# Gated recurrent layer, causal attention and top-two mixture of four experts

A Trainium2 kernel in Tile, and a series of changes to it. Each change is traced through the code, then its result is given.

`first_half` walks eight blocks of 128 time steps: `project` normalizes and projects a block, `recur` runs the 128-step tanh recurrence, `mix` gates and normalizes it, and for each of four batches `qkv`, `attend` and `gate_in` follow. `attend` finds each head's row maximum in a first score pass, folds it negated into a spare query channel, and sums the exponentials against `v_all`, whose extra column of ones gives the denominator. `second_half` runs the four experts on every block with weights from `gate`, adds them to columns `M:` of `y` and normalizes. The Tensor engine fills PSUM, the Vector and Scalar engines evacuate it, GpSimd does SBUF-only arithmetic, and intermediate blocks pass through DRAM tiles. Tiles of one tag share a pool's slots, and the scheduler derives waits from recorded reads and writes.

## The inputs

The reference program's inputs, by name, type and shape:

~~~text
L0_attn_x: float32 [4, 1024, 256]
L0_attn_W_state: float32 [256, 256]
L0_attn_b_state: float32 [256]
L0_attn_W_gate: float32 [256, 256]
L0_attn_b_gate: float32 [256]
L0_ffn_n1_w: float32 [256]
L0_ffn_n2_w: float32 [256]
L0_ffn_wq: float32 [256, 256]
L0_ffn_wk: float32 [256, 256]
L0_ffn_wv: float32 [256, 256]
L0_ffn_wo: float32 [256, 256]
L0_ffn_qn_w: float32 [16]
L0_ffn_kn_w: float32 [16]
L0_ffn_gate_w: float32 [4, 256]
L0_ffn_e0_up: float32 [512, 256]
L0_ffn_e0_down: float32 [256, 512]
L0_ffn_e1_w1: float32 [512, 256]
L0_ffn_e1_w2: float32 [512, 256]
L0_ffn_e1_down: float32 [256, 512]
L0_ffn_e2_l1: float32 [512, 256]
L0_ffn_e2_l2: float32 [512, 512]
L0_ffn_e2_l3: float32 [512, 512]
L0_ffn_e2_l4: float32 [256, 512]
L0_ffn_e3_down: float32 [256, 256]
L0_ffn_e3_up: float32 [512, 256]
L0_ffn_e3_out: float32 [256, 512]
~~~

## The kernel

This version passes the check below.

~~~python
from contextlib import ExitStack
import concourse.bass as bass
import concourse.tile as tile
from concourse import mybir
from concourse.masks import make_identity
from concourse._compat import with_exitstack
F32 = mybir.dt.float32
U32 = mybir.dt.uint32
AF = mybir.ActivationFunctionType
ALU = mybir.AluOpType
AX = mybir.AxisListType
PSUM = bass.MemoryType.PSUM
DRAM = bass.MemoryType.DRAM
P = 128
B, T, C = 4, 1024, 256
NCC = C // P
NI = T // P
H, HD = 16, 16
NHC = 4
NT = B * NI
M = 64
CO = C - M
E = 4
HID = 512
NHID = HID // P
LN_EPS = 1e-5
RMS_EPS = 1.1920929e-07
FMAX = 3.4028234663852886e38
NEG = -3.0e38
@with_exitstack
def kernel_body(
    ctx: ExitStack,
    tc: tile.TileContext,
    x: bass.AP,
    w_sg: bass.AP,
    vecs: bass.AP,
    w_qk: bass.AP,
    w_v: bass.AP,
    w_o: bass.AP,
    w_gate: bass.AP,
    e0_up: bass.AP,
    e0_down: bass.AP,
    e1_w1: bass.AP,
    e1_w2: bass.AP,
    e1_down: bass.AP,
    e2_l1: bass.AP,
    e2_l2: bass.AP,
    e2_l3: bass.AP,
    e2_l4: bass.AP,
    e3_down: bass.AP,
    e3_up: bass.AP,
    e3_out: bass.AP,
    out: bass.AP,
):
    nc = tc.nc
    const = ctx.enter_context(tc.tile_pool(name="const", bufs=1))
    stat = ctx.enter_context(tc.tile_pool(name="stat", bufs=4))
    dram = ctx.enter_context(tc.tile_pool(name="dram", bufs=1, space=DRAM))
    x1_d = [dram.tile([P, B, C], F32, name=f"x1_d{i}") for i in range(NI)]
    x2_d = [dram.tile([P, B, C], F32, name=f"x2_d{i}") for i in range(NI)]
    xfT_d = [dram.tile([P, NCC, B * P], F32, name=f"xfT_d{i}") for i in range(NI)]
    ident = const.tile([P, P], F32, name="ident")
    make_identity(nc, ident)
    mhalf = const.tile([P, 2 * H], F32, name="mhalf")
    nc.gpsimd.memset(mhalf, -0.5)
    vec = const.tile([P, 10], F32, name="vec")
    nc.sync.dma_start(vec, vecs)
    n1_w, n2_w = vec[:, 0:2], vec[:, 2:4]
    b_s = vec[:, 4:6]
    qn_w, kn_w = vec[:, 8:9], vec[:, 9:10]
    hb_g = const.tile([P, NCC], F32, name="hb_g")
    nc.vector.tensor_scalar_mul(hb_g, vec[:, 6:8], 0.5)
    wts = const.tile([P, NT, E], F32, name="wts")
    def rsqrt(var, eps, tag):
        n = var.shape[1]
        r = stat.tile([P, n], F32, tag=tag, name=tag)
        nc.gpsimd.tensor_scalar(r, var, eps, None, ALU.add)
        nc.gpsimd.tensor_tensor(r, r, mhalf[:, :n], ALU.pow)
        return r
    def moments(tiles, tag):
        mv = stat.tile([P, len(tiles), 2], F32, tag=tag, name=tag)
        for n, t in enumerate(tiles):
            st6 = stat.tile([P, 6], F32, tag="st6", name="st6")
            nc.vector.bn_stats(st6, t)
            nc.vector.bn_aggr(mv[:, n, :], st6)
        return mv
    first_half(
        tc, stat, rsqrt, moments, ident, mhalf, hb_g, wts,
        x, w_sg, w_qk, w_v, w_o, w_gate, x1_d, x2_d, xfT_d,
        n1_w, n2_w, b_s, qn_w, kn_w,
    )
    second_half(
        tc, stat, rsqrt, moments, wts,
        e0_up, e0_down, e1_w1, e1_w2, e1_down, e2_l1, e2_l2, e2_l3, e2_l4,
        e3_down, e3_up, e3_out, x1_d, x2_d, xfT_d, out,
    )
@with_exitstack
def first_half(
    ctx, tc, stat, rsqrt, moments, ident, mhalf, hb_g, wts,
    x, w_sg, w_qk, w_v, w_o, w_gate, x1_d, x2_d, xfT_d,
    n1_w, n2_w, b_s, qn_w, kn_w,
):
    nc = tc.nc
    wp = ctx.enter_context(tc.tile_pool(name="wp", bufs=1))
    cp = ctx.enter_context(tc.tile_pool(name="cp", bufs=2))
    tp = ctx.enter_context(tc.tile_pool(name="tp", bufs=2))
    ps_m = ctx.enter_context(tc.tile_pool(name="ps_m", bufs=3, space=PSUM))
    ps_s = ctx.enter_context(tc.tile_pool(name="ps_s", bufs=2, space=PSUM))
    ps_a = ctx.enter_context(tc.tile_pool(name="ps_a", bufs=1, space=PSUM))
    def load(ap, shape, name, eng):
        t = wp.tile(shape, F32, name=name)
        eng.dma_start(t, ap.rearrange("(k p) n -> p k n", p=P))
        return t
    wsg = load(w_sg, [P, NCC, 2 * C], "wsg", nc.scalar)
    wqk = load(w_qk, [P, NCC, 2 * C], "wqk", nc.scalar)
    wv = load(w_v, [P, NCC, C], "wv", nc.scalar)
    wo = load(w_o, [P, NCC, CO], "wo", nc.scalar)
    wg = load(w_gate, [P, NCC, E], "wg", nc.scalar)
    mask = wp.tile([P, 4 * P], F32, name="mask")
    nc.gpsimd.memset(mask, 0.0)
    nc.gpsimd.affine_select(
        out=mask[:, 3 * P :], in_=mask[:, 3 * P :], pattern=[[-1, P]],
        compare_op=ALU.is_ge, fill=NEG, base=0, channel_multiplier=1,
    )
    low = wp.tile([P, E, E], F32, name="low")
    nlow = wp.tile([P, E, E], F32, name="nlow")
    nc.gpsimd.memset(low, 0.0)
    nc.gpsimd.memset(nlow, 1.0)
    for e in range(1, E):
        nc.gpsimd.memset(low[:, e, :e], 1.0)
        nc.gpsimd.memset(nlow[:, e, :e], 0.0)
    kT = wp.tile([P, NHC, B, T], F32, name="kT")
    v_all = wp.tile([P, B, NI, H, HD + 1], F32, name="v_all")
    nc.gpsimd.memset(
        v_all.rearrange("p b i h d -> p (b i h) d")[:, :, HD : HD + 1], 1.0
    )
    qk_pads = []
    for n in range(2):
        t = wp.tile([P, 2, H, 32], F32, name=f"qk_pad{n}")
        nc.gpsimd.memset(t, 0.0)
        nc.gpsimd.memset(t[:, 1, :, HD : HD + 1], 1.0)
        qk_pads.append(t)
    def project(i):
        x_c = cp.tile([P, B, C], F32, tag="x_c", name=f"x_c{i}")
        nc.sync.dma_start(x_c, x[:, i * P : (i + 1) * P, :].rearrange("b p c -> p b c"))
        mv = moments([x_c[:, b, :] for b in range(B)], "mv0")
        r = rsqrt(mv[:, :, 1], LN_EPS, "r0")
        lnT = cp.tile([P, NCC, B, P], F32, tag="lnT", name=f"lnT{i}", bufs=1)
        for b2 in range(B // 2):
            pt = ps_m.tile([P, 4, P], F32, tag="m", name="pt")
            for bb in range(2):
                b = 2 * b2 + bb
                ln = tp.tile([P, C], F32, tag="ln", name="ln")
                nc.vector.tensor_scalar(
                    ln, x_c[:, b, :], mv[:, b, 0:1], r[:, b : b + 1],
                    ALU.subtract, ALU.mult,
                )
                for cc in range(NCC):
                    nc.tensor.transpose(
                        pt[:, 2 * cc + bb, :], ln[:, cc * P : (cc + 1) * P], ident
                    )
            nc.scalar.copy(
                lnT[:, :, 2 * b2 : 2 * b2 + 2, :],
                pt.rearrange("p (k b) t -> p k b t", k=NCC),
            )
        st = cp.tile([P, NCC * B, P], F32, tag="st", name=f"st{i}")
        g = cp.tile([P, NCC * B, P], F32, tag="g", name=f"g{i}")
        for half in range(2):
            for dc in range(NCC):
                pp = ps_m.tile([P, B * P], F32, tag="m", name="pp")
                for cc in range(NCC):
                    nc.tensor.matmul(
                        pp,
                        lhsT=wsg[:, cc, half * C + dc * P : half * C + (dc + 1) * P],
                        rhs=lnT[:, cc].rearrange("p b t -> p (b t)"),
                        start=(cc == 0),
                        stop=(cc == NCC - 1),
                    )
                to = (g if half else st)[:, dc * B : (dc + 1) * B, :]
                to = to.rearrange("p b t -> p (b t)")
                if half:
                    nc.scalar.activation(
                        to, pp, AF.Tanh, bias=hb_g[:, dc : dc + 1], scale=0.5
                    )
                else:
                    nc.vector.tensor_scalar(to, pp, b_s[:, dc : dc + 1], None, ALU.add)
        return x_c, st, g
    def recur(st, prev):
        with tc.high_priority():
            for t in range(P):
                if prev is None:
                    nc.scalar.activation(st[:, :, t], st[:, :, t], AF.Tanh)
                else:
                    s = tp.tile([P, NCC * B], F32, tag="s", name="s")
                    nc.vector.tensor_tensor(s, st[:, :, t], prev, ALU.add)
                    nc.scalar.activation(st[:, :, t], s, AF.Tanh)
                prev = st[:, :, t]
        return prev
    def mix(i, x_c, st, g):
        nc.vector.scalar_tensor_tensor(g, g, 1.0, st, ALU.add, ALU.mult)
        pu = ps_s.tile([P, B, C], F32, tag="s", name="pu")
        for b in range(B):
            for cc in range(NCC):
                nc.tensor.transpose(
                    pu[:, b, cc * P : (cc + 1) * P], g[:, cc * B + b, :], ident
                )
        mv = moments([pu[:, b, :] for b in range(B)], "mv1")
        r = rsqrt(mv[:, :, 1], 4.0 * LN_EPS, "r1")
        x1 = cp.tile([P, B, C], F32, tag="x1", name=f"x1_{i}", bufs=1)
        for b in range(B):
            nc.vector.tensor_scalar(
                x1[:, b, :], pu[:, b, :], mv[:, b, 0:1], r[:, b : b + 1],
                ALU.subtract, ALU.mult,
            )
            nc.gpsimd.tensor_tensor(x1[:, b, :], x1[:, b, :], x_c[:, b, :], ALU.add)
        nc.sync.dma_start(x1_d[i], x1)
        mv2 = moments([x1[:, b, :] for b in range(B)], "mv2")
        r2 = rsqrt(mv2[:, :, 1], LN_EPS, "r2")
        ms = stat.tile([P, B], F32, tag="ms", name="ms")
        nc.gpsimd.tensor_tensor(ms, mv2[:, :, 1], r2, ALU.mult)
        nc.gpsimd.tensor_tensor(ms, ms, r2, ALU.mult)
        r3 = rsqrt(ms, RMS_EPS, "r3")
        xn = cp.tile([P, B, C], F32, tag="xn", name=f"xn{i}")
        for b in range(B):
            nc.vector.tensor_scalar(
                xn[:, b, :], x1[:, b, :], mv2[:, b, 0:1], r2[:, b : b + 1],
                ALU.subtract, ALU.mult,
            )
        return xn, r3
    def scaled_T(src, w, tag):
        pt = ps_m.tile([P, NCC, P], F32, tag="m", name="pt")
        for cc in range(NCC):
            nc.tensor.transpose(pt[:, cc, :], src[:, cc * P : (cc + 1) * P], ident)
        t = tp.tile([P, NCC, P], F32, tag=tag, name=tag)
        nc.scalar.activation(t[:, 0, :], pt[:, 0, :], AF.Copy, scale=w[:, 0:1])
        nc.vector.tensor_scalar(t[:, 1, :], pt[:, 1, :], w[:, 1:2], None, ALU.mult)
        return t
    def qkv(i, b, xn, r3):
        h = tp.tile([P, C], F32, tag="h", name="h")
        nc.gpsimd.tensor_scalar(h, xn[:, b, :], r3[:, b : b + 1], None, ALU.mult)
        hT = scaled_T(h, n1_w, "hT")
        pqk = ps_m.tile([P, 2 * H, HD], F32, tag="m", name="pqk")
        for cc in range(NCC):
            nc.tensor.matmul(
                pqk.rearrange("p h d -> p (h d)"), lhsT=hT[:, cc, :], rhs=wqk[:, cc, :],
                start=(cc == 0), stop=(cc == NCC - 1),
            )
        pv = ps_m.tile([P, H, HD], F32, tag="m", name="pv")
        for cc in range(NCC):
            nc.tensor.matmul(
                pv.rearrange("p h d -> p (h d)"), lhsT=hT[:, cc, :], rhs=wv[:, cc, :],
                start=(cc == 0), stop=(cc == NCC - 1),
            )
        nc.scalar.copy(v_all[:, b, i, :, 0:HD], pv)
        sq = tp.tile([P, 2 * H, HD], F32, tag="sq", name="sq", bufs=1)
        nc.scalar.activation(sq, pqk, AF.Square)
        ss = stat.tile([P, 2 * H], F32, tag="ss", name="ss")
        nc.vector.tensor_reduce(ss, sq, AX.X, ALU.add)
        rq = stat.tile([P, 2 * H], F32, tag="rq", name="rq")
        nc.gpsimd.tensor_scalar(rq[:, :H], ss[:, :H], HD * RMS_EPS, None, ALU.add)
        nc.gpsimd.tensor_scalar(
            rq[:, H:], ss[:, H:], 1.0 / HD, RMS_EPS, ALU.mult, ALU.add
        )
        nc.gpsimd.tensor_tensor(rq, rq, mhalf, ALU.pow)
        pad = qk_pads[b % 2]
        nc.vector.tensor_tensor(
            pad.rearrange("p s h d -> p (s h) d")[:, :, 0:HD],
            pqk,
            rq.unsqueeze(2).to_broadcast([P, 2 * H, HD]),
            ALU.mult,
        )
        pk = ps_m.tile([P, NHC, P], F32, tag="m", name="pk")
        heads_T(pk, pad, 1)
        nc.scalar.activation(
            kT[:, :, b, i * P : (i + 1) * P], pk, AF.Copy, scale=kn_w
        )
        pq = ps_m.tile([P, NHC, P], F32, tag="m", name="pq")
        heads_T(pq, pad, 0)
        qT = tp.tile([P, NHC, P], F32, tag="qT", name="qT")
        nc.vector.tensor_scalar(qT, pq, qn_w, None, ALU.mult)
        return pad, qT
    def heads_T(to, pad, side):
        flat = pad.rearrange("p s h d -> p s (h d)")
        for hc in range(NHC):
            nc.tensor.transpose(to[:, hc, :], flat[:, side, hc * P : (hc + 1) * P], ident)
    def attend(i, b, xn, pad, qT):
        last0 = (i // 4) * 4
        w = (i + 1 - last0) * P
        mx = stat.tile([P, H], F32, tag="mx", name="mx")
        for hp in range(H // 2):
            hc = hp // 2
            slots = [32 * ((2 * hp + n) % 4) for n in range(2)]
            before = None
            if last0:
                s0 = ps_s.tile([P, 2, 4 * P], F32, tag="s", name="s0")
                for n, o in enumerate(slots):
                    nc.tensor.matmul(
                        s0[:, n, :], lhsT=qT[o : o + HD, hc, :],
                        rhs=kT[o : o + HD, hc, b, 0 : 4 * P], start=True, stop=True,
                    )
                before = stat.tile([P, 2], F32, tag="before", name="before")
                nc.vector.tensor_reduce(before, s0, AX.X, ALU.max)
            s1 = ps_s.tile([P, 2, 4 * P], F32, tag="s", name="s1")
            for n, o in enumerate(slots):
                nc.tensor.matmul(
                    s1[:, n, :w], lhsT=qT[o : o + HD, hc, :],
                    rhs=kT[o : o + HD, hc, b, last0 * P : (i + 1) * P],
                    start=True, stop=True,
                )
            for n in range(2):
                masked = tp.tile([P, 4 * P], F32, tag="masked", name="masked", bufs=1)
                nc.vector.tensor_tensor_reduce(
                    out=masked[:, :w], in0=s1[:, n, :w], in1=mask[:, 4 * P - w :],
                    scale=1.0,
                    scalar=before[:, n : n + 1] if last0 else -FMAX,
                    op0=ALU.add, op1=ALU.max,
                    accum_out=mx[:, 2 * hp + n : 2 * hp + n + 1],
                )
        nc.vector.tensor_scalar(
            pad[:, 0, :, HD : HD + 1], mx.unsqueeze(2), -1.0, None, ALU.mult
        )
        pq = ps_m.tile([P, NHC, P], F32, tag="m", name="pq")
        heads_T(pq, pad, 0)
        qm = tp.tile([P, NHC, P], F32, tag="qm", name="qm")
        nc.scalar.activation(qm, pq, AF.Copy, scale=qn_w)
        av = ps_a.tile([P, H, HD + 1], F32, tag="av", name="av")
        for hp in range(H // 2):
            hc = hp // 2
            slots = [32 * ((2 * hp + n) % 4) for n in range(2)]
            ex = []
            for k0 in range(0, i + 1, 4):
                nk = min(4, i + 1 - k0)
                sT = ps_s.tile([P, 2, 4 * P], F32, tag="s", name="sT")
                for kk in range(nk):
                    for n, o in enumerate(slots):
                        nc.tensor.matmul(
                            sT[:, n, kk * P : (kk + 1) * P],
                            lhsT=kT[o : o + 32, hc, b, (k0 + kk) * P : (k0 + kk + 1) * P],
                            rhs=qm[o : o + 32, hc, :],
                            start=True, stop=True,
                        )
                e = tp.tile([P, 2, 4 * P], F32, tag="ex", name="ex", bufs=3)
                nc.scalar.activation(e[:, :, : nk * P], sT[:, :, : nk * P], AF.Exp)
                if k0 + nk == i + 1:
                    diag = e[:, :, (nk - 1) * P : nk * P]
                    nc.gpsimd.affine_select(
                        out=diag, in_=diag, pattern=[[0, 2], [1, P]],
                        compare_op=ALU.is_ge, fill=0.0, base=0, channel_multiplier=-1,
                    )
                ex.append(e)
            for n in range(2):
                for kb in range(i + 1):
                    nc.tensor.matmul(
                        av[:, 2 * hp + n, :],
                        lhsT=ex[kb // 4][:, n, (kb % 4) * P : (kb % 4 + 1) * P],
                        rhs=v_all[:, b, kb, 2 * hp + n, :],
                        start=(kb == 0), stop=(kb == i),
                    )
        rs = stat.tile([P, H, 1], F32, tag="rs", name="rs")
        nc.vector.reciprocal(rs, av[:, :, HD : HD + 1])
        ao = tp.tile([P, H, HD], F32, tag="ao", name="ao")
        nc.vector.tensor_tensor(
            ao, av[:, :, 0:HD], rs.to_broadcast([P, H, HD]), ALU.mult
        )
        pt = ps_m.tile([P, NCC, P], F32, tag="m", name="pt")
        aof = ao.rearrange("p h d -> p (h d)")
        for cc in range(NCC):
            nc.tensor.transpose(pt[:, cc, :], aof[:, cc * P : (cc + 1) * P], ident)
        aoT = tp.tile([P, NCC, P], F32, tag="aoT", name="aoT")
        nc.scalar.copy(aoT, pt)
        po = ps_m.tile([P, CO], F32, tag="m", name="po")
        for cc in range(NCC):
            nc.tensor.matmul(
                po, lhsT=aoT[:, cc, :], rhs=wo[:, cc, :],
                start=(cc == 0), stop=(cc == NCC - 1),
            )
        nc.vector.tensor_tensor(xn[:, b, M:], po, xn[:, b, M:], ALU.add)
    def gate_in(i, b, xn, lg):
        junk = tp.tile([P, C], F32, tag="junk", name="junk", bufs=1)
        ss = stat.tile([P, 1], F32, tag="ss2", name="ss2")
        nc.scalar.activation(junk, xn[:, b, :], AF.Square, accum_out=ss)
        ms = stat.tile([P, 1], F32, tag="ms2", name="ms2")
        nc.gpsimd.tensor_scalar(ms, ss, 1.0 / C, None, ALU.mult)
        r = rsqrt(ms, RMS_EPS, "r4")
        xf = tp.tile([P, C], F32, tag="xf", name="xf")
        nc.gpsimd.tensor_scalar(xf, xn[:, b, :], r, None, ALU.mult)
        xfT = scaled_T(xf, n2_w, "xfT")
        nc.sync.dma_start(xfT_d[i][:, :, b * P : (b + 1) * P], xfT)
        pl = ps_m.tile([P, E], F32, tag="m", name="pl")
        for cc in range(NCC):
            nc.tensor.matmul(
                pl, lhsT=xfT[:, cc, :], rhs=wg[:, cc, :],
                start=(cc == 0), stop=(cc == NCC - 1),
            )
        nc.vector.tensor_copy(lg[:, b, :], pl)
    def gate(i, lg):
        sm = lambda name, shape=(P, B, E): stat.tile(list(shape), F32, tag=name, name=name)
        isn = sm("isn")
        nc.vector.tensor_tensor(isn, lg, lg, ALU.is_equal)
        z = sm("z")
        nc.vector.memset(z, 0.0)
        nc.vector.copy_predicated(z, isn.bitcast(U32), lg)
        nc.vector.tensor_scalar(z, z, FMAX, -FMAX, ALU.min, ALU.max)
        top = sm("top", (P, B, 1))
        nc.vector.tensor_reduce(top, z, AX.X, ALU.max)
        nc.vector.tensor_tensor(z, z, top.to_broadcast([P, B, E]), ALU.subtract)
        pr = sm("pr")
        nc.scalar.activation(pr, z, AF.Exp)
        tot = sm("tot", (P, B, 1))
        nc.vector.tensor_reduce(tot, pr, AX.X, ALU.add)
        nc.vector.reciprocal(tot, tot)
        nc.vector.tensor_tensor(pr, pr, tot.to_broadcast([P, B, E]), ALU.mult)
        gt, ge = sm("gt", (P, B, E, E)), sm("ge", (P, B, E, E))
        full = [P, B, E, E]
        of_j = pr.unsqueeze(2).to_broadcast(full)
        of_i = pr.unsqueeze(3).to_broadcast(full)
        nc.vector.tensor_tensor(gt, of_j, of_i, ALU.is_gt)
        nc.vector.tensor_tensor(ge, of_j, of_i, ALU.is_ge)
        flat = lambda t: t.rearrange("p b i j -> p b (i j)")
        over_b = lambda t: t.rearrange("p i j -> p (i j)").unsqueeze(1).to_broadcast(
            [P, B, E * E]
        )
        nc.vector.tensor_tensor(flat(gt), flat(gt), over_b(nlow), ALU.mult)
        nc.vector.tensor_tensor(flat(ge), flat(ge), over_b(low), ALU.mult)
        nc.vector.tensor_tensor(gt, gt, ge, ALU.add)
        rank = sm("rank")
        nc.vector.tensor_reduce(rank, gt, AX.X, ALU.add)
        w = wts[:, i * B : (i + 1) * B, :]
        nc.vector.scalar_tensor_tensor(w, rank, 1.5, pr, ALU.is_lt, ALU.mult)
        nc.vector.tensor_reduce(tot, w, AX.X, ALU.add)
        nc.vector.tensor_scalar(tot, tot, 1e-8, None, ALU.add)
        nc.vector.reciprocal(tot, tot)
        nc.vector.tensor_tensor(w, w, tot.to_broadcast([P, B, E]), ALU.mult)
        nc.vector.tensor_scalar(w[:, :, 1:2], w[:, :, 1:2], 0.5, None, ALU.mult)
    prev = None
    ahead = project(0)
    for i in range(NI):
        x_c, st, g = ahead
        prev = recur(st, prev)
        if i + 1 < NI:
            ahead = project(i + 1)
        xn, r3 = mix(i, x_c, st, g)
        lg = stat.tile([P, B, E], F32, tag="lg", name="lg")
        for b in range(B):
            pad, qT = qkv(i, b, xn, r3)
            attend(i, b, xn, pad, qT)
            gate_in(i, b, xn, lg)
        nc.sync.dma_start(x2_d[i], xn)
        gate(i, lg)
@with_exitstack
def second_half(
    ctx, tc, stat, rsqrt, moments, wts,
    e0_up, e0_down, e1_w1, e1_w2, e1_down, e2_l1, e2_l2, e2_l3, e2_l4,
    e3_down, e3_up, e3_out, x1_d, x2_d, xfT_d, out,
):
    nc = tc.nc
    wp = ctx.enter_context(tc.tile_pool(name="ewp", bufs=1))
    ip = ctx.enter_context(tc.tile_pool(name="eip", bufs=2))
    hp = ctx.enter_context(tc.tile_pool(name="ehp", bufs=4))
    tp = ctx.enter_context(tc.tile_pool(name="etp", bufs=3))
    ps_h = ctx.enter_context(tc.tile_pool(name="ps_h", bufs=5, space=PSUM))
    ps_o = ctx.enter_context(tc.tile_pool(name="ps_o", bufs=3, space=PSUM))
    N = B * P
    def inputs(i):
        xfT = ip.tile([P, NCC, N], F32, tag="xfT", name=f"e_xfT{i}")
        nc.sync.dma_start(xfT, xfT_d[i])
        y = ip.tile([P, B, C], F32, tag="y", name=f"e_y{i}")
        nc.sync.dma_start(y, x2_d[i])
        x1 = ip.tile([P, B, C], F32, tag="x1", name=f"e_x1{i}")
        nc.sync.dma_start(x1, x1_d[i])
        return xfT, y, x1
    def load(ap, name):
        t = wp.tile([P, ap.shape[0] // P, ap.shape[1]], F32, name=name)
        nc.scalar.dma_start(t, ap.rearrange("(k p) n -> p k n", p=P))
        return t
    ahead = inputs(0)
    u0, d0 = load(e0_up, "u0"), load(e0_down, "d0")
    u1, v1, d1 = load(e1_w1, "u1"), load(e1_w2, "v1"), load(e1_down, "d1")
    l1, l2 = load(e2_l1, "l1"), load(e2_l2, "l2")
    l3, l4 = load(e2_l3, "l3"), load(e2_l4, "l4")
    b3, u3, d3 = load(e3_down, "b3"), load(e3_up, "u3"), load(e3_out, "d3")
    def product(w, m, src):
        ph = ps_h.tile([P, N], F32, tag="h", name="ph")
        nk = w.shape[1]
        for k in range(nk):
            nc.tensor.matmul(
                ph, lhsT=w[:, k, m * P : (m + 1) * P], rhs=src[:, k, :],
                start=(k == 0), stop=(k == nk - 1),
            )
        return ph
    def gelu(w, src):
        n = w.shape[2] // P
        t = hp.tile([P, NHID, N], F32, tag="hid", name="hid")
        for m in range(n):
            nc.scalar.activation(t[:, m, :], product(w, m, src), AF.Gelu)
        return t
    def add_out(e, i, hid, w, y):
        for b in range(B):
            po = ps_o.tile([P, CO], F32, tag="o", name="po")
            nk = w.shape[1]
            for k in range(nk):
                nc.tensor.matmul(
                    po, lhsT=hid[:, k, b * P : (b + 1) * P], rhs=w[:, k, :],
                    start=(k == 0), stop=(k == nk - 1),
                )
            nc.vector.scalar_tensor_tensor(
                y[:, b, M:], po, wts[:, i * B + b, e : e + 1], y[:, b, M:],
                ALU.mult, ALU.add,
            )
    for i in range(NI):
        xfT, y, x1 = ahead
        if i + 1 < NI:
            ahead = inputs(i + 1)
        h0 = gelu(u0, xfT)
        h1 = hp.tile([P, NHID, N], F32, tag="hid", name="h1")
        for m in range(NHID):
            pa = product(u1, m, xfT)
            pb = product(v1, m, xfT)
            t = tp.tile([P, N], F32, tag="t", name="t")
            nc.scalar.activation(t, pa, AF.Tanh, scale=0.5)
            nc.vector.scalar_tensor_tensor(t, t, 1.0, pa, ALU.add, ALU.mult)
            nc.vector.tensor_tensor(h1[:, m, :], pb, t, ALU.mult)
        add_out(0, i, h0, d0, y)
        h2 = gelu(l1, xfT)
        add_out(1, i, h1, d1, y)
        h2 = gelu(l2, h2)
        h3 = gelu(b3, xfT)
        h2 = gelu(l3, h2)
        h3 = gelu(u3, h3)
        add_out(2, i, h2, l4, y)
        add_out(3, i, h3, d3, y)
        mv = moments([y[:, b, :] for b in range(B)], "mv5")
        r = rsqrt(mv[:, :, 1], LN_EPS, "r5")
        for b in range(B):
            nc.vector.tensor_scalar(
                y[:, b, :], y[:, b, :], mv[:, b, 0:1], r[:, b : b + 1],
                ALU.subtract, ALU.mult,
            )
            nc.gpsimd.tensor_tensor(y[:, b, :], y[:, b, :], x1[:, b, :], ALU.add)
        nc.sync.dma_start(
            out[:, i * P : (i + 1) * P, :].rearrange("b p c -> p b c"), y
        )
def kernel(**inputs):
    import numpy as np
    import concourse.bacc as bacc
    from concourse.bass_utils import run_bass_kernel_spmd
    a = {k: np.asarray(v) for k, v in inputs.items()}
    ffn = {k[len("L0_ffn_") :]: v for k, v in a.items() if k.startswith("L0_ffn_")}
    att = {k[len("L0_attn_") :]: v for k, v in a.items() if k.startswith("L0_attn_")}
    def per_channel(v):
        return v.reshape(NCC, P).T
    def per_slot(v):
        slots = np.zeros((4, 32), np.float32)
        slots[:, :HD] = v
        slots[:, HD] = 1.0
        return slots.reshape(P, 1)
    vecs = np.concatenate(
        [per_channel(ffn["n1_w"]), per_channel(ffn["n2_w"]),
         per_channel(att["b_state"]), per_channel(att["b_gate"]),
         per_slot(ffn["qn_w"]), per_slot(ffn["kn_w"])],
        axis=1,
    )
    sent = {
        "x": att["x"],
        "w_sg": np.concatenate([att["W_state"].T, att["W_gate"].T], axis=1),
        "vecs": vecs,
        "w_qk": np.concatenate([ffn["wq"].T, ffn["wk"].T], axis=1),
        "w_v": ffn["wv"].T,
        "w_o": ffn["wo"].T[:, M:],
        "w_gate": ffn["gate_w"].T,
        "e0_up": ffn["e0_up"].T,
        "e0_down": ffn["e0_down"].T[:, M:],
        "e1_w1": ffn["e1_w1"].T,
        "e1_w2": ffn["e1_w2"].T,
        "e1_down": ffn["e1_down"].T[:, M:],
        "e2_l1": ffn["e2_l1"].T,
        "e2_l2": ffn["e2_l2"].T,
        "e2_l3": ffn["e2_l3"].T,
        "e2_l4": ffn["e2_l4"].T[:, M:],
        "e3_down": ffn["e3_down"].T,
        "e3_up": ffn["e3_up"].T,
        "e3_out": ffn["e3_out"].T[:, M:],
    }
    nc = bacc.Bacc("TRN2", target_bir_lowering=False, num_devices=1)
    arrays, args = {}, []
    for name, v in sent.items():
        arrays[f"in_{name}"] = np.ascontiguousarray(v)
        args.append(
            nc.dram_tensor(f"in_{name}", v.shape, F32, kind="ExternalInput").ap()
        )
    args.append(nc.dram_tensor("out_0", (B, T, C), F32, kind="ExternalOutput").ap())
    with tile.TileContext(nc) as tc:
        kernel_body(tc, *args)
    r = run_bass_kernel_spmd(nc, [arrays], core_ids=[0])
    return r.results[0]["out_0"]
~~~

## The check

Each version is built for the chip and then run in the instruction-level simulator with its race detector on. The run must end, and the outputs must be finite and agree with the reference within bounds. A version can fail by a data race (a PSUM bank conflict among them), a semaphore race, a deadlock, NaN or inf, wrong values, a read of memory that it has not written, or a refusal by the build. The simulator fills memory that was never written with NaN and refuses most reads of bytes that still belong to an earlier tile. Tile gives a tile its slot at its first write; tiles of one tag take their slots in the order in which the code first writes them, while other ready work may be reordered; a deadlock over slots is found when the kernel is built.

## Change 1, to the kernel above

~~~diff
--- before.py
+++ after.py
@@ -231,7 +231,7 @@
         pt = ps_m.tile([P, NCC, P], F32, tag="m", name="pt")
         for cc in range(NCC):
             nc.tensor.transpose(pt[:, cc, :], src[:, cc * P : (cc + 1) * P], ident)
-        t = tp.tile([P, NCC, P], F32, tag=tag, name=tag)
+        t = tp.tile([P, NCC, P], F32, tag="T", name=tag)
         nc.scalar.activation(t[:, 0, :], pt[:, 0, :], AF.Copy, scale=w[:, 0:1])
         nc.vector.tensor_scalar(t[:, 1, :], pt[:, 1, :], w[:, 1:2], None, ALU.mult)
         return t
~~~

The tile that `scaled_T` returns takes one tag, `"T"`, so `hT` and `xfT` now share that tag's slots in `tp`. Two things are to be checked: whether every `hT` and `xfT` can be released without waiting on a later first write of tag `"T"`, and whether an `xfT` slot is rewritten only after the DMA to `xfT_d` and the `pl` matmuls have read it.

`tp` has `bufs=2` and `"T"` appears only in `scaled_T`, so two slots of 2 × 128 × 4 = 1024 bytes serve the sequence `hT`, `xfT`, `hT`, `xfT`, one pair per `b`. The last readers of an `hT` are two `pqk` and two `pv` matmuls; those of an `xfT` are its DMA and two `pl` matmuls. When the next `b` writes its `hT`, the source `pt` already holds an `"m"` slot. However, `pqk`, `pv` and `pl` of the current `b` stand before that `pt` in the order of tag `"m"`, so they have already had theirs. No release needs a later `"T"` write, and no circle forms.

A slot passes on only after every accessor of its tile. For `xfT` these include `nc.sync.dma_start(xfT_d[i][:, :, b * P : (b + 1) * P], xfT)`, awaited through its completion semaphore; the Trainium skill's page "DMA: Bandwidth & Descriptors" says the full increment of 16 means that all data has landed. The activation into `t[:, 0, :]` of the slot's next tile therefore follows the store and both matmuls.

Verdict: it passes the check.

Result: the version passed the check.

## Change 2, to the kernel above

~~~diff
--- before.py
+++ after.py
@@ -85,7 +85,7 @@
             nc.vector.bn_aggr(mv[:, n, :], st6)
         return mv
     first_half(
-        tc, stat, rsqrt, moments, ident, mhalf, hb_g, wts,
+        tc, const, stat, rsqrt, moments, ident, vec, hb_g, wts,
         x, w_sg, w_qk, w_v, w_o, w_gate, x1_d, x2_d, xfT_d,
         n1_w, n2_w, b_s, qn_w, kn_w,
     )
@@ -96,7 +96,7 @@
     )
 @with_exitstack
 def first_half(
-    ctx, tc, stat, rsqrt, moments, ident, mhalf, hb_g, wts,
+    ctx, tc, const, stat, rsqrt, moments, ident, vec, hb_g, wts,
     x, w_sg, w_qk, w_v, w_o, w_gate, x1_d, x2_d, xfT_d,
     n1_w, n2_w, b_s, qn_w, kn_w,
 ):
@@ -261,7 +261,7 @@
         nc.gpsimd.tensor_scalar(
             rq[:, H:], ss[:, H:], 1.0 / HD, RMS_EPS, ALU.mult, ALU.add
         )
-        nc.gpsimd.tensor_tensor(rq, rq, mhalf, ALU.pow)
+        nc.gpsimd.tensor_tensor(rq, rq, mhalf_of(2 * H), ALU.pow)
         pad = qk_pads[b % 2]
         nc.vector.tensor_tensor(
             pad.rearrange("p s h d -> p (s h) d")[:, :, 0:HD],
@@ -279,6 +279,10 @@
         qT = tp.tile([P, NHC, P], F32, tag="qT", name="qT")
         nc.vector.tensor_scalar(qT, pq, qn_w, None, ALU.mult)
         return pad, qT
+    def mhalf_of(n):
+        return mh[:, :n]
+    mh = wp.tile([P, 2 * H], F32, name="mh")
+    nc.gpsimd.memset(mh, -0.5)
     def heads_T(to, pad, side):
         flat = pad.rearrange("p s h d -> p s (h d)")
         for hc in range(NHC):
@@ -339,7 +343,7 @@
                             rhs=qm[o : o + 32, hc, :],
                             start=True, stop=True,
                         )
-                e = tp.tile([P, 2, 4 * P], F32, tag="ex", name="ex", bufs=3)
+                e = tp.tile([P, 2, 4 * P], F32, tag="ex", name="ex", bufs=4)
                 nc.scalar.activation(e[:, :, : nk * P], sT[:, :, : nk * P], AF.Exp)
                 if k0 + nk == i + 1:
                     diag = e[:, :, (nk - 1) * P : nk * P]
~~~

`first_half` takes `const` and `vec` instead of `mhalf`, `qkv` reads a new constant `mh` through `mhalf_of`, and tag `"ex"` gets four buffers instead of three. Two things are to be checked: whether `mh` is defined and filled with -0.5 before `qkv` reads it, and whether all SBUF pools open in `first_half` fit in a partition with the added `mh` and fourth `ex` slot.

`mh = wp.tile([P, 2 * H], F32, name="mh")` and its memset stand in the body of `first_half`, ahead of the loop that calls `qkv`. `mhalf_of` therefore finds `mh` bound, and the recorded write-then-read edge puts the memset before the `ALU.pow`. The first place holds.

In `tp`, `ln`, `h`, `hT`, `ao`, `aoT`, `xf` and `xfT` take two slots of 1 KiB each, 14 KiB. `qT` and `qm` take 8 KiB, `sq` and `masked` 4 KiB, `junk` 1 KiB, `s` 64 bytes. An `e` is 2 × 512 × 4 = 4 KiB, so `bufs=4` makes 16 KiB. The pool needs 43 KiB and 64 bytes.

Open beside it are `const` with 1248 bytes, `stat` with 7040, `wp` with 122656 (`kT` is 65536 and `v_all` 34816 of them, `mh` 128) and `cp` with 40960. That is 171904 bytes, or 167.875 KiB. The Trainium skill's page "SBUF — State Buffer" puts the usable partition at 208 KiB, which leaves no more than 40.125 KiB. `tp` cannot be placed.

Verdict: the build refuses it.

Result: the version was refused by the build.

~~~text
ValueError: Not enough space for pool "tp" with 43.0625 kb per partition, max_allocated=0 in MemoryType.SB. There was 39.96875 kb per partition left
  Pool allocated at kernel.py:106
  line 597, in kernel: kernel_body(tc, *args)
~~~

## Change 3, to the kernel above

~~~diff
--- before.py
+++ after.py
@@ -287,34 +287,33 @@
         last0 = (i // 4) * 4
         w = (i + 1 - last0) * P
         mx = stat.tile([P, H], F32, tag="mx", name="mx")
-        for hp in range(H // 2):
-            hc = hp // 2
-            slots = [32 * ((2 * hp + n) % 4) for n in range(2)]
+        slots = [slice(32 * j, 32 * j + 32) for j in range(4)]
+        def scores(hc, k0, k1):
+            ss = []
+            for j in range(4):
+                o = 32 * j
+                s = ps_m.tile([P, 4 * P], F32, tag="m", name="s")
+                nc.tensor.matmul(
+                    s[:, : k1 - k0], lhsT=qT[o : o + HD, hc, :],
+                    rhs=kT[o : o + HD, hc, b, k0:k1], start=True, stop=True,
+                )
+                ss.append(s)
+            return ss
+        for hc in range(NHC):
             before = None
             if last0:
-                s0 = ps_s.tile([P, 2, 4 * P], F32, tag="s", name="s0")
-                for n, o in enumerate(slots):
-                    nc.tensor.matmul(
-                        s0[:, n, :], lhsT=qT[o : o + HD, hc, :],
-                        rhs=kT[o : o + HD, hc, b, 0 : 4 * P], start=True, stop=True,
-                    )
-                before = stat.tile([P, 2], F32, tag="before", name="before")
-                nc.vector.tensor_reduce(before, s0, AX.X, ALU.max)
-            s1 = ps_s.tile([P, 2, 4 * P], F32, tag="s", name="s1")
-            for n, o in enumerate(slots):
-                nc.tensor.matmul(
-                    s1[:, n, :w], lhsT=qT[o : o + HD, hc, :],
-                    rhs=kT[o : o + HD, hc, b, last0 * P : (i + 1) * P],
-                    start=True, stop=True,
-                )
-            for n in range(2):
+                before = stat.tile([P, 4], F32, tag="before", name="before")
+                for j, s in enumerate(scores(hc, 0, 4 * P)):
+                    nc.vector.tensor_reduce(before[:, j : j + 1], s, AX.X, ALU.max)
+            for j, s in enumerate(scores(hc, last0 * P, (i + 1) * P)):
+                h = 4 * hc + j
                 masked = tp.tile([P, 4 * P], F32, tag="masked", name="masked", bufs=1)
                 nc.vector.tensor_tensor_reduce(
-                    out=masked[:, :w], in0=s1[:, n, :w], in1=mask[:, 4 * P - w :],
+                    out=masked[:, :w], in0=s[:, :w], in1=mask[:, 4 * P - w :],
                     scale=1.0,
-                    scalar=before[:, n : n + 1] if last0 else -FMAX,
+                    scalar=before[:, j : j + 1] if last0 else -FMAX,
                     op0=ALU.add, op1=ALU.max,
-                    accum_out=mx[:, 2 * hp + n : 2 * hp + n + 1],
+                    accum_out=mx[:, h : h + 1],
                 )
         nc.vector.tensor_scalar(
             pad[:, 0, :, HD : HD + 1], mx.unsqueeze(2), -1.0, None, ALU.mult
~~~

The row-maximum pass of `attend` now handles four heads per `hc`, with `scores` writing four one-bank tiles `s` from `ps_m` before returning them. Two things are to be checked: whether the fourth `s` of a call can obtain one of the three `"m"` slots, and whether `h = 4 * hc + j` pairs each column of `mx` and `before` with the right head.

`s = ps_m.tile([P, 4 * P], F32, tag="m", name="s")` is 512 × 4 = 2048 bytes, one bank, and `ps_m` has `bufs=3`. The code lists four matmuls before any reader, yet the reader of the first `s` depends on the first matmul and on no later `s`. It is `tensor_reduce` into `before`, or `tensor_tensor_reduce` with `mask`, `masked` and the finished `before`. While the fourth matmul waits on the Tensor engine, the Vector engine runs that ready read; its end frees a bank and the fourth matmul takes it. Earlier `"m"` tiles such as `pk` and `pq` are emptied by their own copies, so they hold no slot indefinitely.

`qk_pads` gives each head 32 columns and `heads_T` cuts them 128 at a time, so chunk `hc` holds head 4·hc + j from partition 32·j. `scores` reads `qT` and `kT` there with `o = 32 * j`, and `enumerate` keeps that order. Column `j` of `before` meets the same `j`, and `h` runs once over 0 to 15. `k1 - k0` equals `w` in the second call, so only written columns are read.

Verdict: it passes the check.

Result: the version passed the check.
